# A change to a kernel

A Trainium2 kernel in raw Bass. Each change is traced through the code before it is run; then its result is given, and at the end why.

## The inputs

From the reference program:

~~~python
kernel_name = 'mk_rec_standalone_d1_rec_r8_7a23cd'
~~~

The reference program's inputs, by name, type and shape:

~~~text
r_dense_inputs: float32 [2048, 13]
r_sparse_inputs: int32 [2048, 26]
L0_rec_emb_tables: float32 [26, 12500, 64]
L0_rec_bot_W0: float32 [13, 512]
L0_rec_bot_b0: float32 [512]
L0_rec_bot_g0: float32 [512]
L0_rec_bot_beta0: float32 [512]
L0_rec_bot_W1: float32 [512, 256]
L0_rec_bot_b1: float32 [256]
L0_rec_bot_g1: float32 [256]
L0_rec_bot_beta1: float32 [256]
L0_rec_bot_W2: float32 [256, 64]
L0_rec_bot_b2: float32 [64]
L0_rec_bot_g2: float32 [64]
L0_rec_bot_beta2: float32 [64]
L0_rec_top_W0: float32 [415, 512]
L0_rec_top_b0: float32 [512]
L0_rec_top_g0: float32 [512]
L0_rec_top_beta0: float32 [512]
L0_rec_top_W1: float32 [512, 256]
L0_rec_top_b1: float32 [256]
L0_rec_top_g1: float32 [256]
L0_rec_top_beta1: float32 [256]
L0_rec_top_W2: float32 [256, 1]
L0_rec_top_b2: float32 [1]
L0_rec_top_g2: float32 [1]
L0_rec_top_beta2: float32 [1]
~~~

## The kernel

This version passes the check below. Lines that stand in the diff are not repeated here, as marked.

~~~python
from contextlib import ExitStack
import concourse.bass as bass
from concourse import mybir
F32 = mybir.dt.float32
I32 = mybir.dt.int32
U32 = mybir.dt.uint32
ALU = mybir.AluOpType
ACT = mybir.ActivationFunctionType
P = 128
B = 2048
NF = 26
V = NF + 1
D = 64
VOCAB = 12500
DENSE = 13
H0, H1 = 512, 256
K0, K1 = H0 // P, H1 // P
EPS = 1e-5
QUAD = 32
NQ = P // QUAD
# ... lines 21 to 27 stand in the diff
RX = UNIT // NQ
ZM = NF
CHUNK = 512
CHUNKS = B // CHUNK
CU = CHUNK // UNIT
PW = NF
PARAMS = {}
for _net in ("bot", "top"):
    for _layer, _w in ((0, K0), (1, K1), (2, 1)):
        for _what in ("b", "g", "beta"):
            PARAMS[_net, _what, _layer] = (sum(w for _, w in PARAMS.values()), _w)
PARAMS["top", "W", 2] = (sum(w for _, w in PARAMS.values()), K1)
NPARAM = sum(w for _, w in PARAMS.values())
def group_pairs(g):
    return range(g * GROUP, min((g + 1) * GROUP, TP))
def quadrant_columns(q):
    return min(ZC, NF - ZC * q)
def rec_program(nc, idx, table, dense_t, params, identity, bw0, bw1, bw2, tw0x, twx, tw1, out):
    ctx = ExitStack()
    with ctx:
        def sb(name, shape, dt=F32):
            return ctx.enter_context(nc.sbuf_tensor(name, shape, dt))
        def ps(name, shape):
            return ctx.enter_context(nc.psum_tensor(name, shape, F32))
        def sem(name):
            return ctx.enter_context(nc.semaphore(name))
        idx_raw = sb("idx_raw", [P, PARTS * PW], I32)
        idx_neg = sb("idx_neg", [P, PARTS * PW])
        idx_wrapped = sb("idx_wrapped", [P, PARTS * PW])
        idx_clamped = sb("idx_clamped", [P, (PARTS + SLOTS) * PW])
# ... lines 58 to 65 stand in the diff
        hidden1 = sb("hidden1", [P, K1, B])
        dense_sb = sb("dense_sb", [DENSE, B])
        par = sb("par", [P, NPARAM])
        ident = sb("ident", [P, P])
        bw0_sb = sb("bw0_sb", [DENSE, H0])
        w1_sb = {"bot": sb("bw1_sb", [P, K0, H1]), "top": sb("tw1_sb", [P, K0, H1])}
        w1_scaled = sb("w1_scaled", [P, K0, H1])
        bw2_sb = sb("bw2_sb", [P, K1, 2 * D])
        w2_scaled = sb("w2_scaled", [P, K1, 2 * D])
        tw0_sb = sb("tw0_sb", [P, ZC, H0])
        twx_sb = sb("twx_sb", [P, H0])
        stats = {("bot", 0): sb("stats_b0", [P, K0, CHUNKS, 6]), ("bot", 1): sb("stats_b1", [P, K1, CHUNKS, 6]),
                 ("bot", 2): sb("stats_b2", [P, 1, CHUNKS, 6]), ("top", 0): sb("stats_t0", [P, K0, PARTS, 6]),
                 ("top", 1): sb("stats_t1", [P, K1, CHUNKS, 6])}
        norm = {key: sb("norm_%s%d" % key, [P, 10, K0]) for key in
                [(n, l) for n in ("bot", "top") for l in range(3)]}
        moments = {key: sb("moments_%s%d" % key, [P, K0, 2]) for key in stats}
        bias1 = {"bot": sb("bias1_bot", [P, K1]), "top": sb("bias1_top", [P, K1])}
        bias2 = {"bot": sb("bias2_bot", [P, 1]), "top": sb("bias2_top", [P, 1])}
# ... lines 85 to 90 stand in the diff
        neg_mean = sb("neg_mean", [P, 1])
        logit_sq = sb("logit_sq", [P, CHUNK])
# ... lines 93 to 102 stand in the diff
        bw1_loaded = sem("bw1_loaded")
        ident_loaded = sem("ident_loaded")
        top_loaded = sem("top_loaded")
        base_ready = sem("base_ready")
        idx_step = sem("idx_step")
        cleared = sem("cleared")
        consts_ready = sem("consts_ready")
# ... lines 110 to 115 stand in the diff
        z_started = sem("z_started")
        z_done = sem("z_done")
        z_taken_v = sem("z_taken_v")
        z_taken_a = sem("z_taken_a")
# ... lines 120 to 130 stand in the diff
        scaled_a = {k: sem("scaled_a_%s%d" % k) for k in (("bot", 0), ("top", 0))}
        fold_done = {k: sem("fold_done_%s%d" % k) for k in scaled_v}
        bias_ready = {k: sem("bias_ready_%s%d" % k) for k in scaled_v}
        x_ready = sem("x_ready")
        logits_done = sem("logits_done")
        logit_summed = sem("logit_summed")
        mean_ready = sem("mean_ready")
        sq_summed = sem("sq_summed")
        mean_done = sem("mean_done")
        sqmean_done = sem("sqmean_done")
        prob_ready = sem("prob_ready")
        stored = sem("stored")
        def p_col(net, what, layer):
            at, width = PARAMS[net, what, layer]
# ... lines 145 to 159 stand in the diff
        @block.sync
        def _(sp):
            sp.dma_start(idx_raw[:, :], idx).then_inc(idx_loaded, 16)
            sp.dma_start(dense_sb[:, :], dense_t).then_inc(bottom_loaded, 16)
            sp.dma_start(bw0_sb[:, :], bw0).then_inc(bottom_loaded, 16)
            sp.dma_start(par[:, :], params).then_inc(bottom_loaded, 16)
            sp.dma_start(w1_sb["bot"][:, :, :], bw1.rearrange("(k p) n -> p k n", p=P)).then_inc(bw1_loaded, 16)
            for dup in range(2):
                sp.dma_start(bw2_sb[:, :, dup * D:(dup + 1) * D],
                             bw2.rearrange("(k p) n -> p k n", p=P)).then_inc(bw1_loaded, 16)
            sp.dma_start(ident[:, :], identity).then_inc(ident_loaded, 16)
            sp.dma_start(tw0_sb[:, :, :], tw0x).then_inc(top_loaded, 16)
            sp.dma_start(twx_sb[:, :], twx).then_inc(top_loaded, 16)
            sp.dma_start(w1_sb["top"][:, :, :], tw1.rearrange("(k p) n -> p k n", p=P)).then_inc(top_loaded, 16)
            sp.wait_ge(prob_ready, 1)
            sp.dma_start(out, prob[0:P:QUAD, :, :].rearrange("p a b -> p (a b)")).then_inc(stored, 16)
            sp.wait_ge(stored, 16)
        @block.gpsimd
        def _(pool):
# ... lines 179 to 185 stand in the diff
                    for k in range(TP):
                        for h in range(2):
                            col = 2 * k + h
                            pool.indirect_dma_start(
# ... lines 190 to 195 stand in the diff
                if k >= len(out_bank):
                    pe.wait_ge(relu_done[net, layer], k - len(out_bank) + 1)
                return out_bank[k % len(out_bank)]
            def fold_shift(net, weights, layer, width):
                pe.wait_ge(coef_ready[net, layer], 1)
                shift = norm[net, layer][:, 9, :]
                kn = layer_width(net, layer)
                for o in range(width):
                    for k in range(kn):
                        mm = nc.tensor.matmul(small[:, o:o + 1], weights[:, k, o * P:(o + 1) * P],
                                              shift[:, k:k + 1], start=(k == 0), stop=(k == kn - 1))
                mm.then_inc(fold_done[net, layer], 1)
            def layer1(net):
                fold_shift(net, w1_sb[net], 0, K1)
                pe.wait_ge(scaled_v[net, 0], 1)
                pe.wait_ge(scaled_a[net, 0], 1)
                for ch in range(CHUNKS):
                    for o in range(K1):
                        bank = layer_out(net, 1, ch * K1 + o)
                        for k in range(K0):
                            mm = nc.tensor.matmul(bank, w1_scaled[:, k, o * P:(o + 1) * P],
                                                  hidden0[:, k, ch * CHUNK:(ch + 1) * CHUNK],
                                                  start=(k == 0), stop=(k == K0 - 1))
                        mm.then_inc(mm_done[net, 1], 1)
            pe.wait_ge(bottom_loaded, 48)
            for ch in range(CHUNKS):
                for o in range(K0):
                    bank = layer_out("bot", 0, ch * K0 + o)
                    nc.tensor.matmul(bank, bw0_sb[:, o * P:(o + 1) * P], dense_sb[:, ch * CHUNK:(ch + 1) * CHUNK],
                                     start=True, stop=True).then_inc(mm_done["bot", 0], 1)
            pe.wait_ge(bw1_loaded, 48)
            pe.wait_ge(relu_done["bot", 0], CHUNKS * K0)
            layer1("bot")
            pe.wait_ge(bias_ready["bot", 0], 1)
            fold_shift("bot", bw2_sb, 1, 1)
            pe.wait_ge(scaled_v["bot", 1], 1)
            pe.wait_ge(relu_done["bot", 1], CHUNKS * K1)
            for ch in range(CHUNKS):
                bank = layer_out("bot", 2, ch)
                for k in range(K1):
                    mm = nc.tensor.matmul(bank, w2_scaled[:, k, :], hidden1[:, k, ch * CHUNK:(ch + 1) * CHUNK],
                                          start=(k == 0), stop=(k == K1 - 1))
                mm.then_inc(mm_done["bot", 2], 1)
            pe.wait_ge(bias_ready["bot", 1], 1)
# ... lines 240 to 246 stand in the diff
                        pairs = group_pairs(g)
                        pe.wait_ge(landed[s][g], (it + 1) * (len(pairs) * 2 * 16))
                        if g >= 2:
                            pe.wait_ge(tt_written, i * GROUPS + (g - 1))
                        for c, k in enumerate(pairs):
                            tr = nc.tensor.transpose(tr_bank[g % 2][:, c * P:(c + 1) * P],
                                                     emb[:, s, k, :, :].rearrange("p h d -> p (h d)"),
                                                     ident[:, :])
                        tr.then_inc(transposed, 1)
                    pe.wait_ge(tt_written, (i + 1) * GROUPS)
# ... lines 257 to 273 stand in the diff
                        for c in range(ZC):
# ... lines 275 to 282 stand in the diff
            for k in range(K1):
                mm = nc.tensor.matmul(small[:, 8:9], ones[:, :], shift_w2[:, k:k + 1],
                                      start=(k == 0), stop=(k == K1 - 1))
            mm.then_inc(fold_done["top", 1], 1)
            pe.wait_ge(scaled_v["top", 1], 2)
            pe.wait_ge(relu_done["top", 1], CHUNKS * K1)
            for k in range(K1):
                for j in range(CHUNKS):
                    mm = nc.tensor.matmul(out_bank[0][QUAD * j:QUAD * (j + 1), :], tw2_rep[:, k, :],
                                          hidden1[:, k, j * CHUNK:(j + 1) * CHUNK],
                                          start=(k == 0), stop=(k == K1 - 1))
            mm.then_inc(logits_done, 1)
            pe.wait_ge(logit_summed, 1)
            nc.tensor.matmul(out_bank[1][:, 0:1], mean_of[:, :], logit_sum[:, :],
                             start=True, stop=True).then_inc(mean_done, 1)
            pe.wait_ge(sq_summed, 1)
            nc.tensor.matmul(out_bank[2][:, 0:1], mean_of[:, :], sq_sum[:, :],
                             start=True, stop=True).then_inc(sqmean_done, 1)
        @block.scalar
        def _(act):
            def relu_blocks(net, layer, blocks, dest, bias):
                for n, (o, ch) in enumerate(blocks):
# ... lines 305 to 317 stand in the diff
                                                scale=norm[net, 0][:, 8, k:k + 1])
                last.then_inc(scaled_a[net, 0], 1)
                act.wait_ge(bias_ready[net, 0], 1)
                relu_blocks(net, 1, [(o, ch) for ch in range(CHUNKS) for o in range(K1)], hidden1, bias1[net])
            act.wait_ge(bottom_loaded, 48)
            relu_blocks("bot", 0, [(o, ch) for ch in range(CHUNKS) for o in range(K0)], hidden0,
# ... lines 324 to 359 stand in the diff
                                 accum_out=logit_sum[:, :]).then_inc(logit_summed, 1)
            act.wait_ge(logit_summed, 1)
# ... lines 362 to 368 stand in the diff
                                 scale=norm["top", 2][:, 8, 0:1],
                                 bias=norm["top", 2][:, 9, 0:1]).then_inc(prob_ready, 1)
        @block.vector
        def _(dve):
            def chain(semaphore, count):
                done = [count]
                def step(ins):
                    done[0] += 1
                    ins.then_inc(semaphore, 1)
                    dve.wait_ge(semaphore, done[0])
                return step
            def block_stats(net, layer, blocks, src):
                for n, (o, ch) in enumerate(blocks):
                    dve.wait_ge(relu_done[net, layer], n + 1)
                    last = nc.vector.bn_stats(stats[net, layer][:, o, ch, :],
                                              src[:, o, ch * CHUNK:(ch + 1) * CHUNK])
                last.then_inc(stats_done[net, layer], 1)
                dve.wait_ge(stats_done[net, layer], 1)
            def scale_of(net, layer, step):
                v = norm[net, layer]
                w = layer_width(net, layer)
                dve.wait_ge(std_ready[net, layer], 1)
                step(nc.vector.reciprocal(v[:, 2, 0:w], v[:, 1, 0:w]))
                nc.vector.tensor_tensor(v[:, 3, 0:w], v[:, 2, 0:w], p_col(net, "g", layer), ALU.mult)
                step(nc.vector.tensor_tensor(v[:, 4, 0:w], v[:, 2, 0:w], v[:, 2, 0:w], ALU.mult))
                step(nc.vector.scalar_tensor_tensor(out=v[:, 5, 0:w], in0=v[:, 4, 0:w], scalar=-0.5,
                                                    in1=v[:, 0, 0:w], op0=ALU.mult, op1=ALU.mult))
                step(nc.vector.scalar_tensor_tensor(out=v[:, 8, 0:w], in0=v[:, 5, 0:w], scalar=1.5,
                                                    in1=v[:, 3, 0:w], op0=ALU.add, op1=ALU.mult))
            def coefficients(net, layer):
                v = norm[net, layer]
                w = layer_width(net, layer)
                step = chain(bn_step[net, layer], 0)
                for k in range(w):
                    last = nc.vector.bn_aggr(moments[net, layer][:, k, :],
# ... lines 404 to 410 stand in the diff
                                        ALU.subtract).then_inc(coef_ready[net, layer], 1)
            def layer1(net):
                coefficients(net, 0)
                for k in range(K0 // 2):
                    last = nc.vector.tensor_scalar_mul(w1_scaled[:, k, :], w1_sb[net][:, k, :],
                                                       norm[net, 0][:, 8, k:k + 1])
                last.then_inc(scaled_v[net, 0], 1)
                dve.wait_ge(fold_done[net, 0], 1)
                nc.vector.tensor_tensor(bias1[net][:, :], small[:, 0:K1], p_col(net, "b", 1),
                                        ALU.add).then_inc(bias_ready[net, 0], 1)
                block_stats(net, 1, [(o, ch) for ch in range(CHUNKS) for o in range(K1)], hidden1)
            def make_rows(step, cols):
                step(nc.vector.tensor_scalar(idx_neg[:, cols], idx_raw[:, cols], 0.0, float(VOCAB),
                                             ALU.is_lt, ALU.mult))
                step(nc.vector.tensor_tensor(idx_wrapped[:, cols], idx_raw[:, cols], idx_neg[:, cols], ALU.add))
                step(nc.vector.tensor_scalar(idx_clamped[:, cols], idx_wrapped[:, cols], 0.0, float(VOCAB - 1),
                                             ALU.max, ALU.min))
            def stage_part(s, cols):
                nc.vector.tensor_tensor(stage[:, s, :], idx_clamped[:, cols], table_base[:, :],
                                        ALU.add).then_inc(slot_open, 1)
            dve.wait_ge(idx_loaded, 16)
            step = chain(idx_step, 0)
            make_rows(step, slice(0, SLOTS * PW))
            dve.wait_ge(base_ready, 2)
            for s in range(SLOTS):
                stage_part(s, slice(s * PW, (s + 1) * PW))
            make_rows(step, slice(SLOTS * PW, PARTS * PW))
# ... lines 438 to 445 stand in the diff
            layer1("bot")
            coefficients("bot", 1)
            for k in range(K1):
                last = nc.vector.tensor_scalar_mul(w2_scaled[:, k, :], bw2_sb[:, k, :], norm["bot", 1][:, 8, k:k + 1])
            last.then_inc(scaled_v["bot", 1], 1)
            dve.wait_ge(fold_done["bot", 1], 1)
            nc.vector.tensor_tensor(bias2["bot"][:, :], small[:, 0:1], p_col("bot", "b", 2),
                                    ALU.add).then_inc(bias_ready["bot", 1], 1)
# ... lines 454 to 478 stand in the diff
            dve.wait_ge(coef_ready["top", 1], 1)
            nc.vector.tensor_tensor(shift_w2[:, :], norm["top", 1][:, 9, 0:K1], p_col("top", "W", 2),
                                    ALU.mult).then_inc(scaled_v["top", 1], 1)
            for k in range(K1):
                last = nc.vector.tensor_scalar(tw2_rep[:, k, :], ones[:, 0:QUAD], p_col("top", "W", 2)[:, k:k + 1],
                                               norm["top", 1][:, 8, k:k + 1], ALU.mult, ALU.mult)
            last.then_inc(scaled_v["top", 1], 1)
            dve.wait_ge(fold_done["top", 1], 1)
            nc.vector.tensor_tensor(bias2["top"][:, :], small[:, 8:9], p_col("top", "b", 2),
                                    ALU.add).then_inc(bias_ready["top", 1], 1)
            dve.wait_ge(mean_done, 1)
# ... lines 490 to 497 stand in the diff
    import numpy as np
    import concourse.bacc as bacc
    from concourse import mybir as mb
    from concourse.bass_utils import run_bass_kernel_spmd as run
    def get(name):
        return np.ascontiguousarray(inputs[name])
    def columns(vec):
        return vec.reshape(-1, P).T
    dense_t = get("r_dense_inputs").reshape(CHUNKS, UNIT, CU, DENSE).transpose(3, 0, 2, 1).reshape(DENSE, B)
    idx = get("r_sparse_inputs").reshape(CHUNKS, UNIT, CU // 2, 2, TP, 2)
    idx = idx.transpose(5, 1, 0, 2, 4, 3).reshape(P, PARTS * PW)
    params = np.zeros((P, NPARAM), np.float32)
    for (net, what, layer), (at, width) in PARAMS.items():
        vec = get("L0_rec_%s_%s%d" % (net, what, layer)).reshape(-1)
        if vec.size < P:
            vec = np.tile(vec, P // vec.size)
        params[:, at:at + width] = columns(vec)
    w0 = get("L0_rec_top_W0")
    twx = np.zeros((P, H0), np.float32)
    twx[0:D] = w0[0:D]
    tw0x = np.zeros((P, ZC, H0), np.float32)
    for row, (n, m) in enumerate(zip(*np.triu_indices(V, k=1))):
        q, c = divmod(m - 1, ZC)
        tw0x[QUAD * q + n, c] = w0[D + row]
    arrays = {
        "idx": np.ascontiguousarray(idx),
        "table": get("L0_rec_emb_tables").reshape(NF * VOCAB, D),
        "dense_t": np.ascontiguousarray(dense_t),
        "params": params,
        "identity": np.eye(P, dtype=np.float32),
        "bw0": get("L0_rec_bot_W0"), "bw1": get("L0_rec_bot_W1"), "bw2": get("L0_rec_bot_W2"),
        "tw0x": tw0x, "twx": twx, "tw1": get("L0_rec_top_W1"),
    }
    nc = bacc.Bacc("TRN2", target_bir_lowering=False, num_devices=1)
    args = [nc.dram_tensor(k, a.shape, mb.dt.from_np(a.dtype), kind="ExternalInput").ap() for k, a in arrays.items()]
    out = nc.dram_tensor("out", (CHUNKS, CHUNK), mb.dt.float32, kind="ExternalOutput").ap()
    rec_program(nc, *args, out)
    result = run(nc, [arrays], core_ids=[0])
    return result.results[0]["out"].reshape(B, 1)
~~~

## The check

Each version is built for the chip and then run in the instruction-level simulator with its race detector on. The run must end, and the outputs must be finite and agree with the reference within bounds. A version can fail by a data race, a semaphore race, a deadlock, NaN or inf, wrong values, a read of memory that it has not written, or a refusal by the build. The simulator fills memory that was never written with NaN and refuses most reads of bytes that still belong to an earlier tile. The race detector takes semaphore waits and drains, with what follows from them, as order. Queue order serves between TensorE's matmuls and transposes, except in the row-tile case below; on another engine it does not order a compute instruction's write after an earlier compute instruction's read, whatever the distance. It also counts as data races, when nothing orders them, two engines on one PSUM bank and 32-partition quadrant, reads included; two matmuls from different row tiles of one tiling mode into one bank and quadrant; and two Pool instructions in which different Q7 cores both read or both write the same 16 partitions, the cores being counted from each operand's start partition. A wait on an engine's compute instruction covers its earlier compute instructions. Most reads of SBUF or PSUM bytes last written under another tensor's name are refused, padding included.

## Change 1, to the kernel above

~~~diff
--- before.py
+++ after.py
@@ -21,7 +21,12 @@
 ZC = 7
 UNIT = P // 2
 PARTS = B // (2 * UNIT)
-SLOTS = 4
+SLOTS = 3
+LOOPS = (PARTS - 1) // SLOTS
+LAST = PARTS - 1
+LAST_SLOT = LAST % SLOTS
+LAST_GROUPS = ((0, 8), (8, 12), (12, 13))
+HALF = H0 // 2
 TP = NF // 2
 GROUP = 4
 GROUPS = -(-TP // GROUP)
@@ -58,8 +63,11 @@
         table_base = sb("table_base", [P, PW], I32)
         stage = sb("stage", [P, SLOTS, PW], U32)
         emb = sb("emb", [P, SLOTS, TP, 2, D])
-        TT = sb("TT", [P, 2, UNIT, V])
+        emb_last = emb[:, LAST_SLOT, :, :, :].rearrange("p k h d -> p (k h d)").rearrange(
+            "p (h k d) -> p h k d", h=2, k=TP)
+        TT = sb("TT", [P, SLOTS, UNIT, V])
         Zs = sb("Zs", [P, ZC, 2 * UNIT])
+        pre0 = sb("pre0", [P, 2, HALF])
         x_all = sb("x_all", [P, B])
         x_raw = sb("x_raw", [P, B])
         hidden0 = sb("hidden0", [P, K0, B])
@@ -85,6 +93,7 @@
         shift_w2 = sb("shift_w2", [P, K1])
         tw2_rep = sb("tw2_rep", [P, K1, QUAD])
         ones = sb("ones", [P, P])
+        eps_col = sb("eps_col", [P, 1])
         mean_of = sb("mean_of", [P, P])
         logits = sb("logits", [P, CHUNK])
         logit_sum = sb("logit_sum", [P, 1])
@@ -93,10 +102,9 @@
         sq_sum = sb("sq_sum", [P, 1])
         prob = sb("prob", [P, UNIT, CU])
         tr_bank = [ps("tr_bank%d" % k, [P, GROUP * P]) for k in range(2)]
-        z_bank = [ps("z_bank%d" % k, [P, 512]) for k in range(4)]
-        l0_bank = [ps("l0_bank%d" % k, [P, 512]) for k in range(2)]
-        acc_bank = tr_bank + l0_bank
-        out_bank = [bank[:, :] for bank in z_bank]
+        z_bank = [ps("z_bank%d" % k, [P, 512]) for k in range(2)]
+        l0_bank = [ps("l0_bank%d" % k, [P, 512]) for k in range(K0)]
+        out_bank = [bank[:, :] for bank in l0_bank]
         small = tr_bank[1]
         idx_loaded = sem("idx_loaded")
         bottom_loaded = sem("bottom_loaded")
@@ -110,6 +118,7 @@
         slot_open = sem("slot_open")
         part_started = sem("part_started")
         landed = [[sem("landed%d_%d" % (s, g)) for g in range(GROUPS)] for s in range(SLOTS)]
+        landed_last = [[sem("landed_last%d_%d" % (h, g)) for g in range(len(LAST_GROUPS))] for h in range(2)]
         transposed = sem("transposed")
         tt_written = sem("tt_written")
         tt_x_written = sem("tt_x_written")
@@ -120,11 +129,22 @@
         l0_done = sem("l0_done")
         l0_relu = sem("l0_relu")
         top0_stats = sem("top0_stats")
+        last_transposed = sem("last_transposed")
+        last_tt_v = sem("last_tt_v")
+        last_tt_a = sem("last_tt_a")
+        last_z_done = sem("last_z_done")
+        last_taken_v = sem("last_taken_v")
+        last_taken_a = sem("last_taken_a")
+        last_l0 = sem("last_l0")
+        pre0_a = sem("pre0_a")
+        pre0_v = sem("pre0_v")
+        last_back = sem("last_back")
+        last_relu_a = sem("last_relu_a")
+        last_relu_v = sem("last_relu_v")
         mm_done = {k: sem("mm_done_%s%d" % k) for k in (("bot", 0), ("bot", 1), ("bot", 2), ("top", 1))}
         relu_done = {k: sem("relu_done_%s%d" % k) for k in mm_done}
         stats_done = {k: sem("stats_done_%s%d" % k) for k in mm_done}
         bn_step = {k: sem("bn_step_%s%d" % k) for k in norm}
-        var_ready = {k: sem("var_ready_%s%d" % k) for k in norm}
         std_ready = {k: sem("std_ready_%s%d" % k) for k in norm}
         coef_ready = {k: sem("coef_ready_%s%d" % k) for k in norm}
         scaled_v = {k: sem("scaled_v_%s%d" % k) for k in (("bot", 0), ("bot", 1), ("top", 0), ("top", 1))}
@@ -145,15 +165,28 @@
             return par[:, at:at + width]
         def layer_width(net, layer):
             return PARAMS[net, "b", layer][1]
-        def take_z(copy, bank, h, quadrants):
+        def take_z(copy, bank, h, quadrants, x0=0, x1=RX):
             for j in quadrants:
-                src = bank[QUAD * j:QUAD * j + V, 0:RX * ZM].rearrange("p (x c) -> p x c", c=ZM)
+                src = bank[QUAD * j:QUAD * j + V, x0 * ZM:x1 * ZM].rearrange("p (x c) -> p x c", c=ZM)
                 for q in range(NQ):
                     w = quadrant_columns(q)
                     dst = Zs[QUAD * q:QUAD * q + V, 0:w, :].rearrange(
-                        "p c (h x j) -> p h x j c", h=2, j=NQ)[:, h, :, j, :]
+                        "p c (h x j) -> p h x j c", h=2, j=NQ)[:, h, x0:x1, j, :]
                     last = copy(dst, src[:, :, ZC * q:ZC * q + w])
             return last
+        def last_blocks(g):
+            k0, k1 = LAST_GROUPS[g]
+            return [(k, min(k + 2, k1)) for k in range(k0, k1, 2)]
+        def last_tt(copy, h, g, f):
+            nb, n0 = len(last_blocks(g)), 2 * LAST_GROUPS[g][0]
+            bank = tr_bank[(h * len(LAST_GROUPS) + g) % 2]
+            src = bank[f * D:(f + 1) * D, 0:nb * P].rearrange("p (j e b) -> p j e b", j=nb, e=2)
+            if g == len(LAST_GROUPS) - 1:
+                return copy(TT[0:D, h, :, n0:n0 + 2].rearrange("p b e -> p e b"), src[:, 0, :, :])
+            dst = TT[0:D, h, :, n0:n0 + 4 * nb].rearrange("p b (j n) -> p j n b", n=4)
+            return copy(dst[:, :, 2 * f:2 * f + 2, :], src)
+        def last_columns(h):
+            return slice(LAST * 2 * UNIT + h * UNIT, LAST * 2 * UNIT + (h + 1) * UNIT)
         def act_copy(dst, src):
             return nc.scalar.activation(dst, src, ACT.Copy)
         block = ctx.enter_context(nc.Block())
@@ -179,7 +212,7 @@
             for e in range(2):
                 pool.iota(table_base[e * UNIT:(e + 1) * UNIT, :], pattern=[[2 * VOCAB, TP], [0, 2]],
                           base=e * VOCAB, channel_multiplier=0).then_inc(base_ready, 1)
-            with pool.Fori(0, PARTS // SLOTS) as it:
+            with pool.Fori(0, LOOPS) as it:
                 for s in range(SLOTS):
                     pool.wait_ge(slot_open, it * SLOTS + (s + 1))
                     pool.sem_inc(part_started, 1)
@@ -190,6 +223,16 @@
                                 out=emb[:, s, k, h, :], out_offset=None, in_=table,
                                 in_offset=bass.IndirectOffsetOnAxis(ap=stage[:, s, col:col + 1], axis=0),
                             ).then_inc(landed[s][k // GROUP], 16)
+            pool.wait_ge(slot_open, PARTS)
+            pool.sem_inc(part_started, 1)
+            for h in range(2):
+                for g, (k0, k1) in enumerate(LAST_GROUPS):
+                    for k in range(k0, k1):
+                        col = 2 * k + h
+                        pool.indirect_dma_start(
+                            out=emb_last[:, h, k, :], out_offset=None, in_=table,
+                            in_offset=bass.IndirectOffsetOnAxis(ap=stage[:, LAST_SLOT, col:col + 1], axis=0),
+                        ).then_inc(landed_last[h][g], 16)
         @block.tensor
         def _(pe):
             def layer_out(net, layer, k):
@@ -240,7 +283,7 @@
             pe.wait_ge(ident_loaded, 16)
             pe.wait_ge(top_loaded, 48)
             pe.wait_ge(cleared, 1)
-            with pe.Fori(0, PARTS // SLOTS) as it:
+            with pe.Fori(0, LOOPS) as it:
                 for s in range(SLOTS):
                     i = it * SLOTS + s
                     for g in range(GROUPS):
@@ -257,17 +300,17 @@
                     pe.wait_ge(tt_x_written, i + 1)
                     pe.sem_inc(z_started, 1)
                     for h in range(2):
-                        bank = z_bank[s % 2 * 2 + h]
+                        bank = z_bank[h]
                         for x in range(RX):
                             for j in range(NQ):
-                                one = TT[h * D:(h + 1) * D, s % 2, x * NQ + j, :]
+                                one = TT[h * D:(h + 1) * D, s, x * NQ + j, :]
                                 mm = nc.tensor.matmul(bank[QUAD * j:QUAD * j + V, x * ZM:(x + 1) * ZM],
                                                       one, one[:, 1:V], start=True, stop=True)
                         mm.then_inc(z_done, 1)
                     pe.wait_ge(z_taken_v, (i + 1) * 2)
                     pe.wait_ge(z_taken_a, (i + 1) * 2)
                     for o in range(K0):
-                        acc = acc_bank[o][:, 0:2 * UNIT]
+                        acc = l0_bank[o][:, 0:2 * UNIT]
                         cols = slice(o * P, (o + 1) * P)
                         nc.tensor.matmul(acc, twx_sb[:, cols], x_all[:, bass.ds(i * (2 * UNIT), 2 * UNIT)],
                                          start=True, stop=False)
@@ -275,8 +318,48 @@
                             mm = nc.tensor.matmul(acc, tw0_sb[:, c, cols], Zs[:, c, :],
                                                   start=False, stop=(c == ZC - 1))
                         mm.then_inc(l0_done, 1)
-                    pe.wait_ge(l0_relu, i * K0 + 2)
-            pe.wait_ge(l0_relu, PARTS * K0)
+            pe.wait_ge(l0_relu, LAST * K0)
+            for h in range(2):
+                for g in range(len(LAST_GROUPS)):
+                    n = h * len(LAST_GROUPS) + g
+                    pe.wait_ge(landed_last[h][g], (LAST_GROUPS[g][1] - LAST_GROUPS[g][0]) * 16)
+                    if n >= 2:
+                        pe.wait_ge(last_tt_v, n - 1)
+                        pe.wait_ge(last_tt_a, n - 1)
+                    for c, (k, k_end) in enumerate(last_blocks(g)):
+                        tr = nc.tensor.transpose(tr_bank[n % 2][0:(k_end - k) * D, c * P:(c + 1) * P],
+                                                 emb_last[:, h, k:k_end, :].rearrange("p k d -> p (k d)"),
+                                                 ident[:, :])
+                    tr.then_inc(last_transposed, 1)
+                pe.wait_ge(last_tt_v, (h + 1) * len(LAST_GROUPS))
+                pe.wait_ge(last_tt_a, (h + 1) * len(LAST_GROUPS))
+                pe.wait_ge(tt_x_written, PARTS)
+                for y in range(2):
+                    for x in range(y * RX // 2, (y + 1) * RX // 2):
+                        for j in range(NQ):
+                            one = TT[0:D, h, x * NQ + j, :]
+                            mm = nc.tensor.matmul(z_bank[y][QUAD * j:QUAD * j + V, x * ZM:(x + 1) * ZM],
+                                                  one, one[:, 1:V], start=True, stop=True)
+                    mm.then_inc(last_z_done, 1)
+                pe.wait_ge(last_taken_v, (h + 1) * 2)
+                pe.wait_ge(last_taken_a, (h + 1) * 2)
+                for c in range(-1, ZC):
+                    for f in range(2):
+                        acc = l0_bank[h][f * UNIT:(f + 1) * UNIT, 0:HALF]
+                        cols = slice(f * HALF, (f + 1) * HALF)
+                        if c < 0:
+                            mm = nc.tensor.matmul(acc, x_all[:, last_columns(h)], twx_sb[:, cols],
+                                                  start=True, stop=False)
+                        else:
+                            mm = nc.tensor.matmul(acc, Zs[:, c, h * UNIT:(h + 1) * UNIT], tw0_sb[:, c, cols],
+                                                  start=False, stop=(c == ZC - 1))
+                mm.then_inc(last_l0, 1)
+                for t, (copied, relu) in enumerate(((pre0_a, last_relu_a), (pre0_v, last_relu_v))):
+                    pe.wait_ge(copied, h + 1)
+                    if h > 0:
+                        pe.wait_ge(relu, h)
+                    nc.tensor.transpose(l0_bank[2 + t][:, 0:P], pre0[:, h, t * P:(t + 1) * P],
+                                        ident[:, :]).then_inc(last_back, 1)
             layer1("top")
             pe.wait_ge(scaled_v["top", 1], 1)
             pe.wait_ge(bias_ready["top", 0], 1)
@@ -305,13 +388,14 @@
                     act.wait_ge(mm_done[net, layer], n + 1)
                     nc.scalar.activation(dest[:, o, ch * CHUNK:(ch + 1) * CHUNK], out_bank[n % len(out_bank)],
                                          ACT.Relu, bias=bias[:, o:o + 1]).then_inc(relu_done[net, layer], 1)
-            def std(net, layer):
-                act.wait_ge(var_ready[net, layer], 1)
-                w = layer_width(net, layer)
-                nc.scalar.activation(norm[net, layer][:, 1, 0:w], norm[net, layer][:, 0, 0:w],
-                                     ACT.Sqrt).then_inc(std_ready[net, layer], 1)
+            def std(net, layer, var, ready, count):
+                act.wait_ge(ready, count)
+                nc.scalar.activation(norm[net, layer][:, 1, 0:layer_width(net, layer)], var, ACT.Sqrt,
+                                     bias=eps_col[:, :]).then_inc(std_ready[net, layer], 1)
+            def layer_std(net, layer):
+                std(net, layer, moments[net, layer][:, 0:layer_width(net, layer), 1], bn_step[net, layer], 1)
             def layer1(net):
-                std(net, 0)
+                layer_std(net, 0)
                 act.wait_ge(coef_ready[net, 0], 1)
                 for k in range(K0 // 2, K0):
                     last = nc.scalar.activation(w1_scaled[:, k, :], w1_sb[net][:, k, :], ACT.Copy,
@@ -324,36 +408,59 @@
                         p_col("bot", "b", 0))
             act.wait_ge(bw1_loaded, 48)
             layer1("bot")
-            std("bot", 1)
+            layer_std("bot", 1)
             act.wait_ge(bias_ready["bot", 1], 1)
             relu_blocks("bot", 2, [(0, ch) for ch in range(CHUNKS)], x_raw[:, :].rearrange("p (a b) -> p a b", a=1),
                         bias2["bot"])
-            std("bot", 2)
+            layer_std("bot", 2)
             act.wait_ge(coef_ready["bot", 2], 1)
             nc.scalar.activation(x_all[:, :], x_raw[:, :], ACT.Identity, scale=norm["bot", 2][:, 8, 0:1],
                                  bias=norm["bot", 2][:, 9, 0:1]).then_inc(x_ready, 1)
             act.wait_ge(x_ready, 1)
             act.wait_ge(cleared, 1)
-            with act.Fori(0, PARTS // SLOTS) as it:
+            with act.Fori(0, LOOPS) as it:
                 for s in range(SLOTS):
                     i = it * SLOTS + s
                     for h in range(2):
                         half = slice(h * D, (h + 1) * D)
-                        last = nc.scalar.activation(TT[half, s % 2, :, NF:V].rearrange("p b v -> p (b v)"),
+                        last = nc.scalar.activation(TT[half, s, :, NF:V].rearrange("p b v -> p (b v)"),
                                                     x_all[half, bass.ds(i * (2 * UNIT) + h * UNIT, UNIT)],
                                                     ACT.Copy)
                     last.then_inc(tt_x_written, 1)
                     for h in range(2):
                         act.wait_ge(z_done, i * 2 + (h + 1))
-                        take_z(act_copy, z_bank[s % 2 * 2 + h], h, (2, 3)).then_inc(z_taken_a, 1)
+                        take_z(act_copy, z_bank[h], h, (2, 3)).then_inc(z_taken_a, 1)
                     for o in range(K0):
                         act.wait_ge(l0_done, i * K0 + (o + 1))
                         nc.scalar.activation(hidden0[:, o, bass.ds(i * (2 * UNIT), 2 * UNIT)],
-                                             acc_bank[o][:, 0:2 * UNIT], ACT.Relu,
+                                             l0_bank[o][:, 0:2 * UNIT], ACT.Relu,
                                              bias=p_col("top", "b", 0)[:, o:o + 1]).then_inc(l0_relu, 1)
+            for h in range(2):
+                last = nc.scalar.activation(TT[0:D, h, :, NF:V].rearrange("p b v -> p (b v)"),
+                                            x_all[0:D, last_columns(h)], ACT.Copy)
+            last.then_inc(tt_x_written, 1)
+            for h in range(2):
+                for g in range(len(LAST_GROUPS)):
+                    if len(last_blocks(g)) > 1:
+                        act.wait_ge(last_transposed, h * len(LAST_GROUPS) + g + 1)
+                        last = last_tt(act_copy, h, g, 1)
+                        last.then_inc(last_tt_a, 1)
+                    else:
+                        act.sem_inc(last_tt_a, 1)
+                for y in range(2):
+                    act.wait_ge(last_z_done, h * 2 + y + 1)
+                    take_z(act_copy, z_bank[y], h, (2, 3), y * RX // 2, (y + 1) * RX // 2).then_inc(last_taken_a, 1)
+                act.wait_ge(last_l0, h + 1)
+                nc.scalar.activation(pre0[:, h, 0:P], l0_bank[h][:, 0:P], ACT.Copy).then_inc(pre0_a, 1)
+                act.wait_ge(last_back, h * 2 + 1)
+                for f in range(2):
+                    last = nc.scalar.activation(hidden0[:, 2 * f, last_columns(h)],
+                                                l0_bank[2][:, f * UNIT:(f + 1) * UNIT], ACT.Relu,
+                                                bias=p_col("top", "b", 0)[:, 2 * f:2 * f + 1])
+                last.then_inc(last_relu_a, 1)
             act.wait_ge(top_loaded, 48)
             layer1("top")
-            std("top", 1)
+            layer_std("top", 1)
             act.wait_ge(logits_done, 1)
             act.wait_ge(bias_ready["top", 1], 1)
             nc.scalar.activation(logits[:, :], out_bank[0], ACT.Relu, bias=bias2["top"][:, :],
@@ -362,7 +469,7 @@
             act.wait_ge(mean_ready, 1)
             nc.scalar.activation(logit_sq[:, :], logits[:, :], ACT.Square, bias=neg_mean[:, :],
                                  accum_out=sq_sum[:, :]).then_inc(sq_summed, 1)
-            std("top", 2)
+            std("top", 2, out_bank[2][:, 0:1], sqmean_done, 1)
             act.wait_ge(coef_ready["top", 2], 1)
             nc.scalar.activation(prob[:, :, :].rearrange("p b u -> p u b"),
                                  logits[:, :].rearrange("p (u b) -> p u b", u=CU), ACT.Sigmoid,
@@ -404,7 +511,7 @@
                                              stats[net, layer][:, k, :, :].rearrange("p a b -> p (a b)"))
                 step(last)
                 mean, var = moments[net, layer][:, 0:w, 0], moments[net, layer][:, 0:w, 1]
-                nc.vector.tensor_scalar_add(v[:, 0, 0:w], var, EPS).then_inc(var_ready[net, layer], 1)
+                step(nc.vector.tensor_scalar_add(v[:, 0, 0:w], var, EPS))
                 scale_of(net, layer, step)
                 step(nc.vector.tensor_tensor(v[:, 7, 0:w], v[:, 8, 0:w], mean, ALU.mult))
                 nc.vector.tensor_tensor(v[:, 9, 0:w], p_col(net, "beta", layer), v[:, 7, 0:w],
@@ -438,8 +545,9 @@
             nc.vector.memset(Zs[:, :, :], 0.0).then_inc(cleared, 1)
             nc.vector.memset(idx_clamped[:, PARTS * PW:(PARTS + SLOTS) * PW], 0.0).then_inc(consts_ready, 1)
             nc.vector.memset(ones[:, :], 1.0).then_inc(consts_ready, 1)
+            nc.vector.memset(eps_col[:, :], EPS).then_inc(consts_ready, 1)
             nc.vector.memset(mean_of[:, :], 1.0 / (QUAD * B)).then_inc(consts_ready, 1)
-            dve.wait_ge(consts_ready, 3)
+            dve.wait_ge(consts_ready, 4)
             dve.wait_ge(bottom_loaded, 48)
             block_stats("bot", 0, [(o, ch) for ch in range(CHUNKS) for o in range(K0)], hidden0)
             dve.wait_ge(bw1_loaded, 48)
@@ -454,25 +562,47 @@
             block_stats("bot", 2, [(0, ch) for ch in range(CHUNKS)], x_raw[:, :].rearrange("p (a b) -> p a b", a=1))
             coefficients("bot", 2)
             dve.wait_ge(cleared, 1)
-            with dve.Fori(0, PARTS // SLOTS) as it:
+            with dve.Fori(0, LOOPS) as it:
                 for s in range(SLOTS):
                     i = it * SLOTS + s
                     for g in range(GROUPS):
                         n0, w = 2 * group_pairs(g)[0], 2 * len(group_pairs(g))
                         dve.wait_ge(transposed, i * GROUPS + (g + 1))
                         nc.vector.tensor_copy(
-                            TT[:, s % 2, :, n0:n0 + w].rearrange("p b n -> p n b"),
+                            TT[:, s, :, n0:n0 + w].rearrange("p b n -> p n b"),
                             tr_bank[g % 2][:, 0:w * UNIT].rearrange("p (n b) -> p n b", n=w),
                         ).then_inc(tt_written, 1)
                     stage_part(s, bass.ds((i + SLOTS) * PW, PW))
                     for h in range(2):
                         dve.wait_ge(z_done, i * 2 + (h + 1))
-                        take_z(nc.vector.tensor_copy, z_bank[s % 2 * 2 + h], h, (0, 1)).then_inc(z_taken_v, 1)
+                        take_z(nc.vector.tensor_copy, z_bank[h], h, (0, 1)).then_inc(z_taken_v, 1)
                     for o in range(K0):
                         dve.wait_ge(l0_relu, i * K0 + (o + 1))
                         nc.vector.bn_stats(stats["top", 0][:, o, bass.ds(i, 1), :].rearrange("p a b -> p (a b)"),
                                            hidden0[:, o, bass.ds(i * (2 * UNIT), 2 * UNIT)],
                                            ).then_inc(top0_stats, 1)
+            for h in range(2):
+                for g in range(len(LAST_GROUPS)):
+                    dve.wait_ge(last_transposed, h * len(LAST_GROUPS) + g + 1)
+                    last_tt(nc.vector.tensor_copy, h, g, 0).then_inc(last_tt_v, 1)
+                for y in range(2):
+                    dve.wait_ge(last_z_done, h * 2 + y + 1)
+                    take_z(nc.vector.tensor_copy, z_bank[y], h, (0, 1), y * RX // 2,
+                           (y + 1) * RX // 2).then_inc(last_taken_v, 1)
+                dve.wait_ge(last_l0, h + 1)
+                nc.vector.tensor_copy(pre0[:, h, P:HALF], l0_bank[h][:, P:HALF]).then_inc(pre0_v, 1)
+                dve.wait_ge(last_back, h * 2 + 2)
+                for f in range(2):
+                    o = 2 * f + 1
+                    last = nc.vector.tensor_scalar(hidden0[:, o, last_columns(h)],
+                                                   l0_bank[3][:, f * UNIT:(f + 1) * UNIT],
+                                                   p_col("top", "b", 0)[:, o:o + 1], 0.0, ALU.add, ALU.max)
+                last.then_inc(last_relu_v, 1)
+            dve.wait_ge(last_relu_a, 2)
+            dve.wait_ge(last_relu_v, 2)
+            for o in range(K0):
+                nc.vector.bn_stats(stats["top", 0][:, o, LAST, :],
+                                   hidden0[:, o, LAST * 2 * UNIT:B]).then_inc(top0_stats, 1)
             dve.wait_ge(top0_stats, PARTS * K0)
             layer1("top")
             coefficients("top", 1)
@@ -490,8 +620,9 @@
             nc.vector.tensor_scalar_mul(neg_mean[:, :], out_bank[1][:, 0:1], -1.0).then_inc(mean_ready, 1)
             dve.wait_ge(sqmean_done, 1)
             v = norm["top", 2]
-            nc.vector.tensor_scalar_add(v[:, 0, 0:1], out_bank[2][:, 0:1], EPS).then_inc(var_ready["top", 2], 1)
-            scale_of("top", 2, chain(bn_step["top", 2], 0))
+            step = chain(bn_step["top", 2], 0)
+            step(nc.vector.tensor_scalar_add(v[:, 0, 0:1], out_bank[2][:, 0:1], EPS))
+            scale_of("top", 2, step)
             nc.vector.tensor_scalar(v[:, 9, 0:1], neg_mean[:, :], v[:, 8, 0:1], p_col("top", "beta", 2),
                                     ALU.mult, ALU.add).then_inc(coef_ready["top", 2], 1)
 def kernel(**inputs):
~~~

### Trace

**Step 1. Inventory, in the diff's order.**
- Constants: `SLOTS` 4 to 3. `PARTS` is 2048/128 = 16, so `LOOPS` = 5, `LAST` = 15, `LAST_SLOT` = 0, `HALF` = 256.
- Buffers: `emb_last` is a view of `emb` slot 0; `TT` has 3 slots; `pre0` and `eps_col` are new.
- PSUM: `z_bank` goes to 2, `l0_bank` to 4, and `out_bank` is now the l0 banks.
- Semaphores: `landed_last` and the `last_*`/`pre0_*` set are added, `var_ready` is dropped.
- Helpers: `take_z` gets an x range; `last_blocks`, `last_tt`, `last_columns` are new.
- Pool: 5 trips, then 26 gathers into `emb_last`.
- PE: loop renumbered, `l0_relu` waits changed, tail added.
- ACT: `std` reads the variance directly with bias `eps_col`; tail added.
- DVE: v[0] becomes a chain step, `consts_ready` 3 to 4, tail added, top-2 statistics changed.

**Step 2. Space.** `TT` is 3·64·27·4 = 20736 bytes (was 13824), `emb` 19968 (was 26624), `pre0` 2048. Growth is about 2 KiB. PSUM is 2 + 2 + 4 = 8 banks, as before.

**Step 3. Staging and gathers.** Does the last gather find its indices and a free slot? `slot_open` is 3 at the start and rises once per part. Pool waits for 16, reached after part 12, whose stage call writes slot 12 % 3 = 0 with columns of part 15. Before that DVE has seen `transposed` for all groups of part 12, so emb slot 0 is free. Part 14 stages columns of part 17, up to 18·26, inside the 19·26 of `idx_clamped`; the zeros there come from the memset. `landed_last` counts 8, 4 and 1 gathers, and PE waits for 128, 64 and 16, the full totals.

**Step 4. Main loop with fewer z banks and the dropped wait.** Could part i+1's l0 matmuls overwrite a bank ACT still reads? Trip i = 1: PE waits `z_taken_a >= 4`; ACT gives those increments after the relus of part 0 on its own queue, on its compute copies, and a wait on an engine's compute instruction covers its earlier compute instructions. `z_bank[h]` is rewritten only after `z_taken_v` and `z_taken_a` reach 2·(i+1). Zs is refilled after `z_done` of the next part, which follows PE's reads of Zs in order. `TT[:, s]` is reused three parts later, after both readers' `z_done`. The loop stands.

**Step 5. `std`.** Who writes `eps_col`? A DVE memset, before the chain whose `bn_step` ACT waits on, so it is covered. `bn_step >= 1` is the `bn_aggr` step. v[0] is written by a waited step before `scale_of` reads it.

**Step 6. Tail transposes and TT.** n = 0: four blocks of k pairs, out [128, 512]. n = 1: two blocks. n = 2: one block of 64 rows. `last_tt` maps k = k0 + 2j + f and e to column n0 + 4j + 2f + e = 2k + e, which matches. DVE reads partitions 0-63 and ACT 64-127, in different quadrants, so the shared bank is no conflict here.

`act.sem_inc(last_tt_a, 1)` may fire before copy 0 or copy 1 ends, since the Trainium skill's PSUM page says a sequencer instruction waits only for dispatch. The wait `last_tt_a >= 1` at n = 2 could then be met early. That transpose writes only partitions 0-63, which ACT does not read, and the next write to rows 64-127 follows `last_tt_a >= 3`, needing both copies. No bytes are harmed; a report on the semaphore itself is only possible.

**Step 7. Tail z and first layer.** y = 0 covers x 0..7, y = 1 covers 8..15. All operands lie on partitions 0-63, one row tile. `tt_x_written` reaches 15 + 1 = 16. Each take reads quadrants 0-1 on DVE and 2-3 on ACT. The accumulation puts f = 0 on partitions 0-63 and f = 1 on 64-127 of `l0_bank[h]`, different quadrants, so the two groups' start flags do not disturb each other. Values look right: `pre0` column t·128 + r on partition f·64 + b is feature f·256 + t·128 + r, i.e. o = 2f + t, as `hidden0[:, 2 * f, ...]` and `o = 2 * f + 1` expect.

**Step 8. The evacuation of `l0_bank[h]`.** Are its two readers ordered? ACT:
`act.wait_ge(last_l0, h + 1)` then `nc.scalar.activation(pre0[:, h, 0:P], l0_bank[h][:, 0:P], ACT.Copy)`.
DVE:
`dve.wait_ge(last_l0, h + 1)` then `nc.vector.tensor_copy(pre0[:, h, P:HALF], l0_bank[h][:, P:HALF])`.

At h = 0 PE raises `last_l0` to 1 once. Both engines are released by it. ACT reads bytes 0-511 and DVE bytes 512-1023 of the same 2 KiB bank, on all 128 partitions, hence on all four quadrants. ACT's `pre0_a` and DVE's `pre0_v` are waited on only by PE, afterwards. Neither engine waits on the other between the shared release and its read.

Disjoint columns do not help: the Trainium skill's PSUM page says two engines on one bank and quadrant collide, read against read included, with disjoint columns too. The check counts exactly this. The fault is there on every schedule, and h = 1 repeats it on `l0_bank[1]`.

**Step 9. The back transposes.** t = 0 goes to `l0_bank[2]`, read by ACT alone; t = 1 to `l0_bank[3]`, read by DVE alone. The h = 1 writes wait on `last_relu_a` and `last_relu_v`. The later `bn_stats` wait for both at 2. Nothing further here.

**Step 10. Top layer 2 statistics.** The old `std` waited for `var_ready`, which came after DVE's PSUM read. Now `std("top", 2, out_bank[2][:, 0:1], sqmean_done, 1)` lets ACT read `out_bank[2]` on `sqmean_done`, while DVE after the same wait issues `tensor_scalar_add(v[:, 0, 0:1], out_bank[2][:, 0:1], EPS)`. DVE's wait on `std_ready` sits in `scale_of`, after that read. This is a second unordered pair on one bank, later in the run.

**Step 11. Weighing.** Counts, slots, values and shapes hold up, and no wait lacks its increments. Two places put ACT and DVE on one PSUM bank and quadrant with nothing between them: the `pre0` copies first, the top-2 variance read later. Both hold on every schedule. The early `sem_inc` is only a possibility and ranks below. The forecast is a data race reported at the `l0_bank[0]` copies in the tail.

Verdict before the run: it fails with a data race (chance of passing: 4 in 100).

### Result

The version failed with a semaphore race.

~~~text
SemaphoreRace: PE (I-1132) waits for semaphore $141 last_tt_a >= 1, which can be met by Activation (I-1713) (incremented it to 1) and also by Activation (I-1716) (incremented it to 3): on hardware the wait may pass after either.
~~~

## Trying a fix

Step 6: I-1713, reaching 1, is the `g = 0` copy; I-1716, reaching 3, the `g = 2` `act.sem_inc(last_tt_a, 1)`; the wait is PE's at `n = 2`. The increment needs ordering behind both copies' increments. Steps 8 and 10 hold too: both reader pairs are ordered.

~~~diff
--- before.py
+++ after.py
@@ -447,4 +447,5 @@
                         last.then_inc(last_tt_a, 1)
                     else:
+                        act.wait_ge(last_tt_a, h * len(LAST_GROUPS) + g)
                         act.sem_inc(last_tt_a, 1)
                 for y in range(2):
@@ -470,5 +471,5 @@
             nc.scalar.activation(logit_sq[:, :], logits[:, :], ACT.Square, bias=neg_mean[:, :],
                                  accum_out=sq_sum[:, :]).then_inc(sq_summed, 1)
-            std("top", 2, out_bank[2][:, 0:1], sqmean_done, 1)
+            std("top", 2, out_bank[2][:, 0:1], bn_step["top", 2], 1)
             act.wait_ge(coef_ready["top", 2], 1)
             nc.scalar.activation(prob[:, :, :].rearrange("p b u -> p u b"),
@@ -590,5 +591,5 @@
                     take_z(nc.vector.tensor_copy, z_bank[y], h, (0, 1), y * RX // 2,
                            (y + 1) * RX // 2).then_inc(last_taken_v, 1)
-                dve.wait_ge(last_l0, h + 1)
+                dve.wait_ge(pre0_a, h + 1)
                 nc.vector.tensor_copy(pre0[:, h, P:HALF], l0_bank[h][:, P:HALF]).then_inc(pre0_v, 1)
                 dve.wait_ge(last_back, h * 2 + 2)
~~~

ACT waits for 2, then 5, before its bare increment, so 3 and 6 follow both copies. DVE reads `l0_bank[h]` after `pre0_a`; ACT reads `out_bank[2]` after DVE's first `bn_step`, and DVE's later steps wait for `std_ready`. No wait closes a cycle: ACT's `pre0` copy needs only PE, and DVE's add only `sqmean_done`. No count or space changes. A further fault hidden so far, perhaps in unprinted lines, is the remaining risk. Chance of passing: 85 in 100.

The patched version passed the check.

The run confirms the three edits together; none was tested alone, and the patched version was not run on a chip. The added wait cures the semaphore race, since the plain increment now follows both copies of its half. The fix text said that the increment needs ordering behind both copies' increments, which is stricter than the rule: for the wait at `n = 2`, ordering behind copy 0's increment, or behind PE's wait itself, would do. The two other edits give up overlap: the `pre0` copies no longer start together, and ACT's last square root waits for DVE's add. The bank pair could equally be ordered the other way, with ACT waiting on `pre0_v`.

## Why change 1 failed

The check's rule decides the case: for a wait for at least a count, an increment that the wait did not count, but by which it can also be met, must be ordered after the wait or after the increments that it counted. The plain `act.sem_inc(last_tt_a, 1)` was ordered after neither. By the Trainium skill's PSUM page the sequencer waits only for earlier instructions to be dispatched, so program order behind the copies did not help, and the one-block branch has no `act.wait_ge(last_transposed, ...)`.

Before the change `last_tt_a` did not exist. In the loop each completion count, such as `tt_written` or `z_taken_a`, rides on the copy itself through `then_inc`.

For this wait only the checker objects. The n = 2 transpose writes partitions 0-63 of `tr_bank[0]`, while ACT's copy 0 reads 64-127. The PSUM page lets different quadrants of a bank be accessed together, and rows 64-127 are rewritten only after `last_tt_a >= 3`, which needs both copies.

The trace in hindsight. Step 6 found the mechanism, then closed on "No bytes are harmed; a report on the semaphore itself is only possible". That assumed that a semaphore race needs damaged bytes. The check lists it as a failure of its own beside a data race, so the printed code already decided it: no wait orders the `sem_inc` after copy 0's `then_inc` or after PE's wait for 1.

Step 11 repeated the error by ranking this below the bank conflicts. The wait is also met earlier: PE passes the n = 2 wait before it issues the first-layer matmuls that release the copies of step 8.

Steps 8 and 10 named two further faults, ACT and DVE reading one PSUM bank and quadrant unordered. By the PSUM page both can collide on a chip; no run shows either reported. The patched version orders both pairs and passed a check that counts such pairs.

To carry over. When an engine skips work and a plain `sem_inc` stands in for its completion, check whether that increment can fire while earlier instructions that raise the same semaphore still run. If a wait can then be met by either, it is a semaphore race under this check even where no byte is harmed. The same goes for any other increment that is ordered neither after the wait nor after the increments that the wait counted.
